# A change to a kernel

A Trainium2 kernel in raw Bass. Each change is traced through the code before it is run; then its result is given, and at the end why.

## The inputs

The reference program's inputs, by name, type and shape:

~~~text
x: float32 [32, 32, 256]
itok_B_0_7: int32 [32]
fside_8xS_0: float32 [8, 32]
L0_cond_weights: float32 [8, 32, 32]
L0_attn_W_qkv: float32 [256, 768]
L0_attn_b_qkv: float32 [768]
L0_attn_W_out: float32 [256, 256]
L0_attn_b_out: float32 [256]
L0_cond2_Wg: float32 [256, 1024]
L0_cond2_Wu: float32 [256, 1024]
L0_cond2_Wd: float32 [1024, 256]
L0_cond2_Ag: float32 [8, 256, 16]
L0_cond2_Bg: float32 [8, 16, 1024]
L0_cond2_Au: float32 [8, 256, 16]
L0_cond2_Bu: float32 [8, 16, 1024]
L0_cond2_Ad: float32 [8, 1024, 16]
L0_cond2_Bd: float32 [8, 16, 256]
L0_ffn_W1: float32 [1024, 256]
L0_ffn_W2: float32 [256, 1024]
L0_ffn_W3: float32 [1024, 256]
~~~

## The kernel

This version passes the check below. Parts that the changes do not touch are left out, as marked.

~~~python
from contextlib import ExitStack
import numpy as np
import concourse.bass as bass
from concourse import mybir
F32 = mybir.dt.float32
F32R = mybir.dt.float32r
BF16 = mybir.dt.bfloat16
I32 = mybir.dt.int32
ALU = mybir.AluOpType
ACT = mybir.ActivationFunctionType
AX = mybir.AxisListType
P = 128
B, T, D = 32, 32, 256
TOK = B * T
HALVES = 2
NG = TOK // P
HT = TOK // HALVES
BH = B // HALVES
SLOTS = P // T
GROUPS = BH // SLOTS
DC = D // P
NH, DH = 16, 16
PAIRS = P // (2 * DH)
QUADS = PAIRS // 2
QR = P // QUADS
TILES_S = DC * QUADS
TILES_Y = DC * SLOTS // 2
N, R = 8, 16
H = 1024
HC = H // P
SCALE = 1.0 / DH
MASKED = -1e30
LO_ROW = 32
BIAS_ROWS = LO_ROW + N
C_CAUSAL = 0
C_NROW = C_CAUSAL + T
C_NCOL = C_NROW + N
C_PCOL = C_NCOL + 1
C_PAR = C_PCOL + 1
C_FOUR = C_PAR + 2
C_ODD = C_FOUR + 4
C_SLOT = C_ODD + 2
C_COND = C_SLOT + SLOTS
C_FSIDE = C_COND + T * N
C_BIAS = C_FSIDE + T
C_END = C_BIAS + 4 * DC
B_Q, B_K, B_V, B_O = (C_BIAS + i * DC for i in range(4))
PACKED = ([DC * DC * P] * 5 + [(DC + 1) * 2 * P] * HC + [HC * P] * 3 + [DC * P] + [DC * 2 * P] * HC)
PACKED_AT = [sum(PACKED[:i]) for i in range(len(PACKED))]
P_A, P_GU, P_D0, P_AD, P_D1, P_BD, P_F = 4, 5, 5 + HC, 6 + HC, 7 + HC, 8 + HC, 9 + HC
W_Q, W_K, W_V, W_OUT, W_GU = 0, 1, 2, 3, 4
W_D = W_GU + HC
W_F = W_D + 2 * DC
BATCHES = W_F + HC
COLS = DC * DC * P
PLACES = 6
RING = PLACES * COLS
STAGES = 3
SOURCES = ([(PACKED_AT[n], 1, COLS) for n in range(W_GU)]
           + [(PACKED_AT[P_GU + m], 2, (DC + 1) * P) for m in range(HC)]
           + [(PACKED_AT[n] + k * COLS, 1, COLS) for n in (P_D0, P_D1) for k in range(2)]
           + [(PACKED_AT[P_F + m], 1, COLS) for m in range(HC)])
OUTS = [(0, 0, 0, HT), (0, 1, 0, HT), (1, 0, 0, HT), (1, 1, 0, HT // 2), (1, 1, HT // 2, HT)]
WARM_UP = 14
ALONE = 6
KEEP_WARM = 7
GU_ORDER = ([(s, m) for s in range(HALVES) for m in range(ALONE)]
            + [(s, m) for s in range(HALVES) for m in range(ALONE, HC)])
EARLY_BANKS = [
    ("xc", 0, 0, 0), ("xc", 0, 1, 1), ("k", 0, 0, 2), ("q", 0, 0, 3), ("k", 0, 1, 4),
    ("xc", 1, 0, 5), ("s", 0, 0, 6), ("s", 0, 1, 7), ("q", 0, 1, 0), ("xc", 1, 1, 1),
    ("s", 0, 2, 3), ("s", 0, 3, 2), ("k", 1, 0, 4), ("q", 1, 0, 0), ("v", 0, 0, 6),
    ("v", 0, 1, 5), ("s", 1, 0, 7), ("s", 1, 1, 1), ("k", 1, 1, 3), ("v", 1, 0, 0),
    ("y", 0, 0, 2), ("y", 0, 1, 4), ("q", 1, 1, 6), ("y", 0, 2, 5), ("y", 0, 3, 7),
    ("v", 1, 1, 1), ("o", 0, 0, 2), ("o", 0, 1, 4), ("s", 1, 2, 5), ("s", 1, 3, 7),
    ("z", 0, 0, 3), ("gate", 0, 0, 6), ("up", 0, 0, 2), ("y", 1, 0, 0), ("y", 1, 1, 4),
    ("gate", 0, 1, 1), ("up", 0, 1, 5), ("gate", 0, 2, 7), ("up", 0, 2, 3), ("y", 1, 2, 0),
    ("y", 1, 3, 4), ("o", 1, 0, 6), ("o", 1, 1, 1), ("gate", 0, 3, 2), ("up", 0, 3, 5),
    ("gate", 0, 4, 0), ("up", 0, 4, 4), ("z", 1, 0, 6), ("gate", 0, 5, 7), ("up", 0, 5, 3),
    ("zd", 0, 0, 1), ("gate", 1, 0, 2), ("up", 1, 0, 5), ("gate", 1, 1, 6), ("up", 1, 1, 0),
    ("gate", 1, 2, 7), ("up", 1, 2, 4), ("gate", 1, 3, 3), ("up", 1, 3, 2),
]
def psum_tiles():
    plan = [((name, s, m), bank) for name, s, m, bank in EARLY_BANKS]
    later = [(a, 1, m) for m in range(4, ALONE) for a in ("gate", "up")]
    later += [(a, s, m) for s in range(HALVES) for m in range(ALONE, HC) for a in ("gate", "up")]
    later += [(f"d{m}", s, 0) for m in range(DC) for s in range(HALVES)]
    later += [("fold", 0, 0), ("fold", 0, 1), ("fold", 0, 2)]
    plan += [(name, (6, 5, 0, 7, 3, 4, 2)[n % 7]) for n, name in enumerate(later)]
    plan += [(("fold", 0, 3), plan[-3][1])]
    last = [(a, s, m) for m in range(HC) for a in ("f1", "f3") for s in range(HALVES)]
    last += [("w2", j, 0) for j in range(len(OUTS))]
    bank_of = dict(plan)
    order = [bank_of[name] for name in [("fold", 0, 0), ("fold", 0, 1), ("fold", 0, 2), ("zd", 0, 0),
                                        ("d0", 0, 0), ("d0", 1, 0), ("d1", 0, 0), ("d1", 1, 0)]]
    plan += [(name, order[n % 8]) for n, name in enumerate(last)]
    held = [0] * 8
    tiles = {}
    for name, bank in plan:
        tiles[name] = (bank, held[bank])
        held[bank] += 1
    return tiles
TILES = psum_tiles()
FINAL_MATMUL = ([("q", 1, 1), ("k", 1, 1), ("v", 1, 1), ("o", 1, 1)] + [("up", 1, m) for m in range(HC)]
                + [("d0", 1, 0)] * 2 + [("d1", 1, 0)] * 2 + [("f3", 1, m) for m in range(HC)])
FF_ORDER = [(s, m) for m in range(HC) for s in range(HALVES)]
GATED = [("up", s, m) for s, m in GU_ORDER] + [("f3", s, m) for s, m in FF_ORDER]
ORDINAL = {name: n for n, name in enumerate(GATED)}
def build(nc, index, first, x_slots, w_stream, matrices, w2_t, x_feat, out):
    with ExitStack() as ctx:
        def sb(name, shape, dt=F32):
            return ctx.enter_context(nc.sbuf_tensor(name, shape, dt))
        def sem(name):
            return ctx.enter_context(nc.semaphore(name))
        const = sb("const", [P, C_END])
        index_i = sb("index_i", [P, NG + B], I32)
        index_f = sb("index_f", [P, NG + B])
        had = sb("had", [P, P], F32R)
        ones = sb("ones", [BIAS_ROWS, P], F32R)
        onehot_slot = sb("onehot_slot", [P, NG, N])
        onehot_n = sb("onehot_n", [P, B])
        fs_both = sb("fs_both", [BIAS_ROWS, T], F32R)
        fs_rows = sb("fs_rows", [BIAS_ROWS, T])
        adapter_row = sb("adapter_row", [P, 1])
        k_bias = sb("k_bias", [P, DC, 4])
        ident_bf = sb("ident_bf", [P, P], BF16)
        causal_bf = sb("causal_bf", [P, 16, T], BF16)
        row_max = sb("row_max", [P, HALVES, TILES_S, 16])
        row_sum = sb("row_sum", [P, HALVES, TILES_S, 16])
        row_inv = sb("row_inv", [P, HALVES, TILES_S, 16])
        resid = sb("resid", [P, DC, TOK])
        raw = sb("raw", [P, STAGES, COLS])
        tmp_a = sb("tmp_a", [P, 4, HT])
        tmp_b = sb("tmp_b", [P, 4, HT])
        w_hi = sb("w_hi", [P, RING], F32R)
        w_lo = sb("w_lo", [P, RING], F32R)
        with ExitStack() as folding:
            w2_fold = folding.enter_context(nc.sbuf_tensor("w2_fold", [P, 2, HC * D], F32))
        with ExitStack() as before_fold:
            a_down = before_fold.enter_context(nc.sbuf_tensor("a_down", [P, HC, B, R], F32))
        w2_hi = sb("w2_hi", [P, HC, D], F32R)
        w2_lo = sb("w2_lo", [P, HC, D], F32R)
        act_hi = sb("act_hi", [P, DC, TOK], F32R)
        act_lo = sb("act_lo", [P, DC, TOK], F32R)
        with ExitStack() as starting:
            def at_start(name, shape, dt=F32):
                return starting.enter_context(nc.sbuf_tensor(name, shape, dt))
            matrix = at_start("matrix", [P, 2 * P])
            cond_sel = at_start("cond_sel", [P, NG, T])
            warm = at_start("warm", [P, HT], BF16)
            ident_rows = at_start("ident_rows", [P, T])
        b_own = [sb("b_own0", [P, 2, 2 * HC, P]), sb("b_own1", [P, 1, 2 * HC, P])]
        with ExitStack() as after_attention:
            def afterwards(name, shape):
                return after_attention.enter_context(nc.sbuf_tensor(name, shape, F32))
            b_own.append(afterwards("b_own2", [P, 1, 2 * HC, P]))
            b_down = afterwards("b_down", [P, HALVES * 2, D])
            zd_slots = afterwards("zd_slots", [P, GROUPS, 2, 2 * T])
        aux_hi = sb("aux_hi", [P, DC, TOK], F32R)
        aux_lo = sb("aux_lo", [P, DC, TOK], F32R)
        with ExitStack() as second_half:
            z_second = second_half.enter_context(nc.sbuf_tensor("z_slots1", [P, GROUPS, 2, 2 * T], F32))
        a_in = sb("a_in", [P, HALVES, 2 * DC, BH, R])
        z_slots = [sb("z_slots0", [P, GROUPS, 2, 2 * T]), z_second]
        q_t, k_x, v_tok, prob, h_hi, h_lo = [], [], [], [], [], []
        for s in range(HALVES):
            with ExitStack() as early:
                def eb(name, shape, dt=F32):
                    return early.enter_context(nc.sbuf_tensor(f"{name}{s}", shape, dt))
                q_t.append(eb("q_t", [P, DC, HT]))
                k_x.append(eb("k_x", [P, DC, BH, 4, T]))
                v_tok.append(eb("v_tok", [P, GROUPS, D]))
                prob.append(eb("prob", [P, TILES_S, 16, T]))
            h_hi.append(sb(f"h_hi{s}", [P, HC, HT], F32R))
            h_lo.append(sb(f"h_lo{s}", [P, HC, HT], F32R))
        flat_k = [k[:, :, :, :, :].rearrange("p c b e t -> p (c b e t)") for k in k_x]
        prob_t = [k.rearrange("p (i r j q) -> p i r j q", i=TILES_S, j=2, q=T) for k in flat_k]
        x_slot = [k[:, 0:GROUPS * D].rearrange("p (g d) -> p g d", d=D) for k in flat_k]
        cond_prod = [k[:, 1024:2048].rearrange("p (g d n) -> p g d n", d=T, n=N) for k in flat_k]
        cond_all = const[:, C_COND:C_COND + T * N].rearrange("p (d n) -> p d n", n=N)
        cond_blk = prob[1][:, 0:2].rearrange("p i r k -> p (i r k)").rearrange("p (g j d) -> p g j d", j=SLOTS, d=T)
        fbias = w_hi[0:BIAS_ROWS, RING - TOK:RING].rearrange("p (b d) -> p b d", d=T)
        idx_slot = index_f[:, 0:NG]
        idx_row = index_f[:, NG:NG + B]
        parity = const[:, C_PAR:C_PAR + 2]
        slot_of_pair = const[:, C_ODD:C_ODD + 2]
        four = const[:, C_FOUR:C_FOUR + 4]
        banks = [ctx.enter_context(nc.psum_tensor(f"bank{i}", [P, HT], F32)) for i in range(8)]
        index_loaded = sem("index_loaded")
        const_loaded = sem("const_loaded")
        fs_loaded = sem("fs_loaded")
        row_made = sem("row_made")
        matrix_loaded = sem("matrix_loaded")
        x_loaded = [sem(f"x_loaded{s}") for s in range(HALVES)]
        resid_loaded = sem("resid_loaded")
        w2_loaded = sem("w2_loaded")
        raw_loaded = [sem(f"raw_loaded{j}") for j in range(STAGES)]
        w_hi_made = sem("w_hi_made")
        w_lo_first = sem("w_lo_first")
        w_lo_made = sem("w_lo_made")
        bank_full = [sem(f"bank_full{i}") for i in range(8)]
        bank_free = [sem(f"bank_free{i}") for i in range(8)]
        setup = sem("setup")
        ident_summed = sem("ident_summed")
        ident_made = sem("ident_made")
        causal_made = sem("causal_made")
        had_made = sem("had_made")
        ones_made = sem("ones_made")
        onehot_n_made = sem("onehot_n_made")
        fs_split = sem("fs_split")
        fbias_made = sem("fbias_made")
        warm_made = sem("warm_made")
        z_even = sem("z_even")
        zd_even = sem("zd_even")
        a_in_loaded = [sem(f"a_in_loaded{s}") for s in range(HALVES)]
        b_own_loaded = [sem(f"b_own_loaded{i}") for i in range(3)]
        b_down_loaded = sem("b_down_loaded")
        a_down_loaded = [sem(f"a_down_loaded{s}") for s in range(HALVES)]
        half_added = [sem(f"half_added{h}") for h in range(2)]
        zd_read = sem("zd_read")
        prod_cond = sem("prod_cond")
        sel_made = sem("sel_made")
        blk_made = sem("blk_made")
        k_bias_made = sem("k_bias_made")
        w2_raw_hi = sem("w2_raw_hi")
        w2_raw_split = sem("w2_raw_split")
        xc_hi_made = sem("xc_hi_made")
        butterfly = sem("butterfly")
        w2_hi_made = sem("w2_hi_made")
        w2_split = sem("w2_split")
        max_made = sem("max_made")
        exp_made = sem("exp_made")
        sum_made = sem("sum_made")
        inv_made = sem("inv_made")
        normed = sem("normed")
        turned = sem("turned")
        spread = sem("spread")
        prob_t_made = [[sem(f"prob_t_made{s}{c}") for c in range(DC)] for s in range(HALVES)]
        keys_first = sem("keys_first")
        y_even = sem("y_even")
        y_hi_made = sem("y_hi_made")
        y_split = sem("y_split")
        x1_hi_made = sem("x1_hi_made")
        x1_split = sem("x1_split")
        prod_hi_made = sem("prod_hi_made")
        prod_split = sem("prod_split")
        y2_hi_made = sem("y2_hi_made")
        out_made = sem("out_made")
        out_stored = sem("out_stored")
        def tile(name, s, m):
            return banks[TILES[name, s, m][0]]
        def wait_full(eng, name, s, m):
            bank, before = TILES[name, s, m]
            eng.wait_ge(bank_full[bank], before + 1)
        def full(ins, name, s, m):
            ins.then_inc(bank_full[TILES[name, s, m][0]], 1)
        def free(ins, name, s, m):
            ins.then_inc(bank_free[TILES[name, s, m][0]], 1)
        def wait_read(eng, name, s, m):
            bank, before = TILES[name, s, m]
            eng.wait_ge(bank_free[bank], before + 1)
        def wait_weights(eng, n):
            if n <= W_V:
                eng.wait_ge(w_lo_first, n + 1)
            else:
                eng.wait_ge(w_lo_made, n - W_V)
        def half(s):
            return slice(s * HT, (s + 1) * HT)
        def y_cols(s, i):
            return q_t[s][:, i // 2, :].rearrange("p (g j n) -> p j g n", g=GROUPS, j=SLOTS // 2)[:, i % 2]
        def y_part(s, i, h):
            return tile("y", s, i)[:, h * 2 * P:(h + 1) * 2 * P].rearrange("p (g n) -> p g n", g=GROUPS)
        def f32(ap):
            return ap.bitcast(F32)
        block = ctx.enter_context(nc.Block())
        @block.sync
        def _(sp):
            sp.dma_start(const[:, :], first).then_inc(const_loaded, 16)
            sp.dma_start(fs_rows[LO_ROW:BIAS_ROWS, :], first[0:N, C_FSIDE:C_FSIDE + T]).then_inc(fs_loaded, 16)
            def load_weights(n):
                if n >= STAGES:
                    wait_weights(sp, n - STAGES)
                at, runs, step = SOURCES[n]
                sp.dma_start(raw[:, n % STAGES, :].rearrange("p (a n) -> p a n", a=runs),
                             w_stream[:, at:at + runs * step].rearrange("p (a n) -> p a n", a=runs)[:, :, 0:COLS // runs])\
                  .then_inc(raw_loaded[n % STAGES], 16)
            def adapter_cols(n, blocks):
                return w_stream[:, PACKED_AT[n]:PACKED_AT[n] + PACKED[n]].rearrange("p (x n r) -> p x n r", x=blocks, n=N)
            def adapters(b0, n):
                _, values = nc.values_load_multi_w_load_instructions(
                    index_i[0:1, NG + b0:NG + b0 + n], engines=[mybir.EngineType.SP], min_val=0, max_val=N - 1,
                    skip_runtime_bounds_check_because="an adapter's index lies in 0 to N - 1, as the reference's gather needs")
                return values
            def load_a_in(s, adapter, b0, b1):
                for b in range(b0, b1):
                    sp.dma_start(a_in[:, s, :, b, :].unsqueeze(2),
                                 adapter_cols(P_A, 2 * DC)[:, :, bass.DynSlice(adapter[b], 1), :])\
                      .then_inc(a_in_loaded[s], 16)
            def load_b_own(i, q0, adapter, b0, n):
                for b in range(b0, b0 + n):
                    at = b // SLOTS % 2 * (P // 2) + b % SLOTS * R
                    blocks = w_stream[bass.DynSlice(adapter[b] * R, R), PACKED_AT[P_GU]:PACKED_AT[P_D0]]\
                        .rearrange("r (x k) -> r x k", x=2 * HC)
                    sp.dma_start(b_own[i][at:at + R, q0 + (b - b0) // (2 * SLOTS)], blocks[:, :, DC * P:])\
                      .then_inc(b_own_loaded[i], 16)
            def load_b_down():
                for b in range(B):
                    if b % 8 == 0:
                        adapter = adapters(b, 8)
                    at = b // SLOTS % 2 * (P // 2) + b % SLOTS * R
                    sp.dma_start(b_down[at:at + R, b // (2 * SLOTS)],
                                 w_stream[bass.DynSlice(adapter[b % 8] * R, R), PACKED_AT[P_BD]:PACKED_AT[P_F]])\
                      .then_inc(b_down_loaded, 16)
            def load_a_down(s, b0, b1):
                for b in range(b0, b1):
                    if b % 8 == 0:
                        adapter = adapters(b, 8)
                    sp.dma_start(a_down[:, :, b, :].unsqueeze(2),
                                 adapter_cols(P_AD, HC)[:, :, bass.DynSlice(adapter[b % 8], 1), :])\
                      .then_inc(a_down_loaded[s], 16)
            for n in range(STAGES):
                load_weights(n)
            sp.dma_start(matrix[:, :], matrices).then_inc(matrix_loaded, 16)
            sp.dma_start(resid[:, :, :], x_feat).then_inc(resid_loaded, 16)
            sp.wait_ge(index_loaded, 16)
            first_half, second_half = adapters(0, BH), adapters(BH, BH)
            load_a_in(0, first_half, 0, 8)
            load_weights(W_OUT)
            load_a_in(0, first_half, 8, BH)
            load_weights(W_GU)
            load_a_in(1, second_half, 0, BH)
            sp.wait_ge(had_made, 1)
            sp.wait_ge(ident_made, 1)
            sp.wait_ge(blk_made, HALVES)
            sp.wait_ge(xc_hi_made, DC + 1)
            load_b_own(0, 0, first_half, 0, BH)
            load_weights(W_GU + 1)
            load_weights(W_GU + 2)
            load_weights(W_GU + 3)
            load_a_down(0, 0, 8)
            load_weights(W_GU + 4)
            load_a_down(0, 8, BH)
            load_weights(W_GU + 5)
            load_b_own(1, 0, second_half, 0, BH // 2)
            wait_full(sp, "o", 1, 1)
            load_b_own(2, 0, second_half, BH // 2, BH // 2)
            load_weights(W_GU + 6)
            load_weights(W_GU + 7)
            load_a_down(1, BH, B)
            load_weights(W_D)
            load_b_down()
            for k in range(1, 2 * DC):
                load_weights(W_D + k)
            wait_read(sp, "up", 1, HC - 1)
            sp.dma_start(tmp_a[:, :, :], w2_t.rearrange("p (j n) -> p j n", j=4)).then_inc(w2_loaded, 16)
            for m in range(HC):
                load_weights(W_F + m)
            for j, (m, s, c0, c1) in enumerate(OUTS):
                sp.wait_ge(out_made, j + 1)
                sp.dma_start(out[m * P:(m + 1) * P, s * HT + c0:s * HT + c1], tmp_b[:, min(j, 3), c0:c1])\
                  .then_inc(out_stored, 16)
            sp.wait_ge(out_stored, len(OUTS) * 16)
        @block.tensor
        def _(pe):
            def claim(name, s, m):
                bank, before = TILES[name, s, m]
                if before:
                    pe.wait_ge(bank_free[bank], before)
                return banks[bank]
            def weights(n):
                wait_weights(pe, n)
                at = n % PLACES * COLS
                return w_hi[:, at:at + COLS], w_lo[:, at:at + COLS]
            def unit(w, u):
                return w[0][:, u * P:(u + 1) * P], w[1][:, u * P:(u + 1) * P]
            def both(tiles, w, xs, start, stop):
                last = []
                for ps, (x_hi, _) in zip(tiles, xs):
                    pe.matmul(ps[:, :], w[0], x_hi, start=start, stop=False)
                for ps, (_, x_lo) in zip(tiles, xs):
                    pe.matmul(ps[:, :], w[0], x_lo, start=False, stop=False)
                for ps, (x_hi, _) in zip(tiles, xs):
                    last.append(pe.matmul(ps[:, :], w[1], x_hi, start=False, stop=stop))
                return last
            def rows(hi, lo, c, ss=(0, 1)):
                return [(hi[:, c, half(s)], lo[:, c, half(s)]) for s in ss]
            def h_rows(k, ss=(0, 1)):
                return [(h_hi[s][:, k, :], h_lo[s][:, k, :]) for s in ss]
            def conditioned(s, c):
                ps = claim("xc", s, c)
                pe.wait_ge(blk_made, s + 1)
                pe.wait_ge(x_loaded[s], 16)
                for g in range(GROUPS):
                    pe.matmul(ps[:, g * P:(g + 1) * P], x_slot[s][:, g, c * P:(c + 1) * P],
                              cond_blk[:, s * GROUPS + g], start=(g == 0), stop=False, skip_group_check=True)
            def conditioned_bias(s, c):
                pe.wait_ge(ones_made, 1)
                pe.wait_ge(fbias_made, s + 1)
                full(pe.matmul(tile("xc", s, c)[:, :], ones[:, :], fbias[:, s * BH:(s + 1) * BH, :], start=False,
                               stop=True, skip_group_check=True), "xc", s, c)
            def projected(name, n, s, m):
                w = weights(n)
                ps = claim(name, s, m)
                for c in range(DC):
                    wait_read(pe, "xc", s, c)
                    last = both([ps], unit(w, m * DC + c), rows(act_hi, act_lo, c, [s]), c == 0, c == DC - 1)
                full(last[0], name, s, m)
            def query(s, m):
                projected("q", W_Q, s, m)
            def key(s, m):
                projected("k", W_K, s, m)
            def v(s, j):
                w = weights(W_V)
                for c in range(DC):
                    wait_read(pe, "xc", s, c)
                ps = claim("v", s, j)
                for g2 in range(2):
                    for c in range(DC):
                        at = s * HT + (2 * j + g2) * P
                        x_hi, x_lo = act_hi[:, c, at:at + P], act_lo[:, c, at:at + P]
                        wv = [a[:, c * D:(c + 1) * D] for a in w]
                        o = ps[:, g2 * D:(g2 + 1) * D]
                        pe.matmul(o, x_hi, wv[0], start=(c == 0), stop=False)
                        pe.matmul(o, x_hi, wv[1], start=False, stop=False)
                        last = pe.matmul(o, x_lo, wv[0], start=False, stop=(c == DC - 1))
                full(last, "v", s, j)
# ... lines 427 to 447 left out
            def fold(j):
                pe.wait_ge(had_made, 1)
                ps = claim("fold", 0, j)
                pe.wait_ge(w2_raw_split, j + 1)
                pe.matmul(ps[:, :], had[:, :], w2_hi[:, 2 * j:2 * j + 2, :], start=True, stop=False)
                full(pe.matmul(ps[:, :], had[:, :], w2_lo[:, 2 * j:2 * j + 2, :], start=False, stop=True),
                     "fold", 0, j)
# ... lines 455 to 472 left out
            def project(s, c, *ms):
                w = weights(W_OUT)
                pe.wait_ge(y_split, DC * s + c + 1)
                for m in ms:
                    ps = claim("o", s, m) if c == 0 else tile("o", s, m)
                    last = both([ps], unit(w, m * DC + c), rows(aux_hi, aux_lo, c, [s]), c == 0, c == DC - 1)
                    if c == DC - 1:
                        full(last[0], "o", s, m)
            def adapters_in(s):
                ps = claim("z", s, 0)
                pe.wait_ge(a_in_loaded[s], 16 * BH)
                for c in range(DC):
                    wait_read(pe, "o", s, c)
                    for a in range(2):
                        for q in range(2):
                            for h in range(2):
                                for e in range(2):
                                    b = (2 * q + h) * SLOTS + 2 * e
                                    at = s * HT + b * T
                                    last = pe.matmul(ps[64 * h + 32 * e:64 * h + 32 * e + 32,
                                                        (2 * a + q) * 2 * T:(2 * a + q + 1) * 2 * T],
                                                     a_in[:, s, a * DC + c, b:b + 2, :].rearrange("p b r -> p (b r)"),
                                                     resid[:, c, at:at + 2 * T],
                                                     start=(c == 0 and a == 0 and q == 0), stop=(c == DC - 1),
                                                     skip_group_check=True)
                full(last, "z", s, 0)
            def gate_up(m, *ss):
                w = weights(W_GU + m)
                for a, name in enumerate(("gate", "up")):
                    tiles = [claim(name, s, m) for s in ss]
                    for c in range(DC):
                        pe.wait_ge(x1_split, DC * ss[-1] + c + 1)
                        both(tiles, unit(w, a * DC + c), rows(act_hi, act_lo, c, ss), c == 0, c == DC - 1)
# ... lines 506 to 522 left out
            def own_rows(name, s, m, rows_, q):
                x = 2 * m + ("gate", "up").index(name)
                return b_own[0][rows_, q, x] if s == 0 else b_own[1 + q][rows_, 0, x]
            def own_z(name, s, rows_, q):
                return z_slots[s][rows_, 2 * ("gate", "up").index(name) + q]
            def gate_up_adapters(*pairs):
                for s in sorted({s for s, _ in pairs}):
                    pe.wait_ge(z_even, s + 1)
                    wait_read(pe, "z", s, 0)
                for s, m in pairs:
                    if s == 0:
                        pe.wait_ge(b_own_loaded[0], 16 * BH)
                    else:
                        pe.wait_ge(b_own_loaded[1], 16 * BH // 2)
                        pe.wait_ge(b_own_loaded[2], 16 * BH // 2)
                tiles = [(a, s, m) for s, m in pairs for a in ("gate", "up")]
                adapters_out(GU_ORDER.index(pairs[0]) // 2, tiles, own_rows, own_z, tiles)
            def down_adapters_in(*pairs):
                for s, m in pairs:
                    pe.wait_ge(a_down_loaded[s], 16 * BH)
                    wait_read(pe, "up", s, m)
                    n = ORDINAL["up", s, m]
                    ps = claim("zd", 0, 0)
                    for q in range(2):
                        for h in range(2):
                            for e in range(2):
                                b = (2 * q + h) * SLOTS + 2 * e
                                ins = pe.matmul(ps[64 * h + 32 * e:64 * h + 32 * e + 32,
                                                   (2 * s + q) * 2 * T:(2 * s + q + 1) * 2 * T],
                                                a_down[:, m, s * BH + b:s * BH + b + 2, :].rearrange("p b r -> p (b r)"),
                                                tmp_b[:, n % 4, b * T:(b + 2) * T], start=(n == 0 and q == 0),
                                                stop=True, skip_group_check=True)
# ... lines 555 to 618 left out
            for s, m in GU_ORDER[10::2]:
                for k in (m, m + 1):
                    gate_up(k, s)
                down_adapters_in(*GU_ORDER[GU_ORDER.index((s, m)) - 2:GU_ORDER.index((s, m))])
                gate_up_adapters((s, m), (s, m + 1))
            def down(m, k0, k1):
                tiles = [tile(f"d{m}", s, 0) for s in range(HALVES)]
                for k in range(k0, k1):
                    w = weights(W_D + 2 * m + k // 4)
                    pe.wait_ge(prod_split, ORDINAL["up", 1, k] + 1)
                    last = both(tiles, unit(w, k % 4), h_rows(k), k == 0, k == HC - 1)
                return last
# ... lines 631 to 675 left out
        def _(act):
            act.dma_start(index_i[:, :], index).then_inc(index_loaded, 16)
            for s in range(HALVES):
                act.dma_start(x_slot[s], x_slots[:, s * GROUPS:(s + 1) * GROUPS, :]).then_inc(x_loaded[s], 16)
            def split_weights(n):
                act.wait_ge(raw_loaded[n % STAGES], 16 * (n // STAGES + 1))
                at = n % PLACES * COLS
                if n >= PLACES:
                    wait_full(act, *FINAL_MATMUL[n - PLACES])
                act.activation(w_hi[:, at:at + COLS], raw[:, n % STAGES, :], ACT.Copy)\
                   .then_inc(w_hi_made, 1)
            def conditioned_hi(s, c):
                wait_full(act, "xc", s, c)
                act.activation(act_hi[:, c, half(s)], tile("xc", s, c)[:, :], ACT.Copy).then_inc(xc_hi_made, 1)
            def queries(s, m):
                wait_full(act, "q", s, m)
                free(act.activation(q_t[s][:, m, :], tile("q", s, m)[:, :], ACT.Identity,
                                    bias=const[:, B_Q + m:B_Q + m + 1]), "q", s, m)
# ... lines 694 to 704 left out
            def evacuate_v(s, j):
                wait_full(act, "v", s, j)
                free(act.activation(v_tok[s][:, 2 * j:2 * j + 2, :], tile("v", s, j)[:, :].rearrange(
                    "p (g d) -> p g d", g=2), ACT.Copy), "v", s, j)
            def exps(s, *tiles):
                for i in tiles:
                    wait_read(act, "s", s, i)
                    act.activation(prob[s][:, i], prob[s][:, i], ACT.Exp, scale=SCALE).then_inc(exp_made, 1)
            def spread_slots(s, *tiles):
                for i in tiles:
                    act.wait_ge(turned, TILES_S * s + i + 1)
                    act.activation(prob_t[s][:, i, :, 1], prob_t[s][:, i, :, 0], ACT.Copy,
                                   scale=slot_of_pair[:, 1:2]).then_inc(spread, 1)
            def even_heads(s, *tiles):
                for i in tiles:
                    wait_full(act, "y", s, i)
                    act.activation(y_cols(s, i), y_part(s, i, 0), ACT.Copy, scale=parity[:, 0:1])\
                       .then_inc(y_even, 1)
            def attention_hi(s, c):
                for i in range(2):
                    wait_read(act, "y", s, 2 * c + i)
                act.activation(aux_hi[:, c, half(s)], q_t[s][:, c, :], ACT.Identity,
                               bias=const[:, B_V + c:B_V + c + 1]).then_inc(y_hi_made, 1)
            def residual_hi(s, m):
                wait_read(act, "o", s, m)
                act.activation(act_hi[:, m, half(s)], resid[:, m, half(s)], ACT.Copy).then_inc(x1_hi_made, 1)
            def evacuate_fold(j):
                wait_full(act, "fold", 0, j)
                free(act.activation(w2_fold[:, 0, 2 * j * D:(2 * j + 2) * D], tile("fold", 0, j)[:, :], ACT.Copy),
                     "fold", 0, j)
            def product_hi(name, s, m, dst):
                wait_read(act, name, s, m)
                act.activation(dst, tmp_b[:, ORDINAL[name, s, m] % 4, :], ACT.Copy).then_inc(prod_hi_made, 1)
            def silu(n, name, s, m):
                if n >= 4:
                    wait_read(act, *GATED[n - 4])
                wait_full(act, name, s, m)
                free(act.activation(tmp_a[:, n % 4, :], tile(name, s, m)[:, :], ACT.Silu), name, s, m)
            def gate(s, m):
                silu(GU_ORDER.index((s, m)), "gate", s, m)
            def hidden_hi(s, m):
                product_hi("up", s, m, h_hi[s][:, m, :])
            def fold_raw_hi(*js):
                act.wait_ge(w2_loaded, 16)
                for j in js:
                    act.activation(w2_hi[:, 2 * j:2 * j + 2, :].rearrange("p k d -> p (k d)"), tmp_a[:, j, :],
                                   ACT.Copy).then_inc(w2_raw_hi, 1)
            def fold_hi(j):
                act.wait_ge(butterfly, 6)
                act.activation(w2_hi[:, 2 * j:2 * j + 2, :].rearrange("p k d -> p (k d)"),
                               w2_fold[:, 1, 2 * j * D:(2 * j + 2) * D], ACT.Copy)\
                   .then_inc(w2_hi_made, 1)
# ... lines 757 to 854 left out
        def _(dve):
            dve.memset(warm[:, :], 0.0).then_inc(warm_made, 1)
            dve.wait_ge(index_loaded, 16)
            dve.tensor_copy(index_f[:, :], index_i[:, :]).then_inc(setup, 1)
            dve.wait_ge(const_loaded, 16)
            dve.wait_ge(setup, 1)
            dve.tensor_tensor(onehot_slot[:, :, :], idx_slot.unsqueeze(2).to_broadcast([P, NG, N]),
                              const[:, C_NROW:C_NROW + N].unsqueeze(1).to_broadcast([P, NG, N]),
                              ALU.is_equal).then_inc(setup, 1)
            def condition_product(s):
                dve.wait_ge(setup, 2)
                dve.tensor_tensor(cond_prod[s], cond_all.unsqueeze(1).to_broadcast([P, GROUPS, T, N]),
                                  onehot_slot[:, s * GROUPS:(s + 1) * GROUPS, :].unsqueeze(2)
                                  .to_broadcast([P, GROUPS, T, N]), ALU.mult).then_inc(prod_cond, 1)
            def batch_onehots():
                dve.wait_ge(setup, 1)
                dve.wait_ge(row_made, 2)
                dve.tensor_scalar(onehot_n[0:2 * LO_ROW, :], idx_row[0:2 * LO_ROW], adapter_row[0:2 * LO_ROW, :], None,
                                  ALU.is_equal).then_inc(onehot_n_made, 1)
            def condition_sum(s):
                dve.wait_ge(prod_cond, s + 1)
                dve.tensor_reduce(cond_sel[:, s * GROUPS:(s + 1) * GROUPS], cond_prod[s], AX.X, ALU.add)\
                   .then_inc(sel_made, 1)
            def condition_blocks(s):
                g = slice(s * GROUPS, (s + 1) * GROUPS)
                dve.wait_ge(sel_made, s + 1)
                dve.tensor_tensor(cond_blk[:, g], cond_sel[:, g].unsqueeze(2)
                                  .to_broadcast([P, GROUPS, SLOTS, T]),
                                  const[:, C_SLOT:C_SLOT + SLOTS].unsqueeze(1).unsqueeze(3)
                                  .to_broadcast([P, GROUPS, SLOTS, T]), ALU.mult).then_inc(blk_made, 1)
            def condition_bias(s):
                b = slice(s * BH, (s + 1) * BH)
                dve.wait_ge(onehot_n_made, 1)
                dve.wait_ge(fs_split, 4)
                dve.tensor_tensor(fbias[:, b], onehot_n[0:BIAS_ROWS, b].unsqueeze(2).to_broadcast([BIAS_ROWS, BH, T]),
                                  f32(fs_both[:, :]).unsqueeze(1).to_broadcast([BIAS_ROWS, BH, T]), ALU.mult)\
                   .then_inc(fbias_made, 1)
            def weights_lo(n):
                at = n % PLACES * COLS
                dve.wait_ge(w_hi_made, n + 1)
                dve.tensor_tensor(w_lo[:, at:at + COLS], raw[:, n % STAGES, :], f32(w_hi[:, at:at + COLS]),
                                  ALU.subtract).then_inc(w_lo_first, 1)
            def conditioned_lo(s, c):
                dve.wait_ge(xc_hi_made, DC * s + c + 1)
                free(dve.tensor_tensor(act_lo[:, c, half(s)], tile("xc", s, c)[:, :],
                                       f32(act_hi[:, c, half(s)]), ALU.subtract), "xc", s, c)
# ... lines 901 to 912 left out
            def keys(s, m, *heads):
                dve.wait_ge(k_bias_made, 1)
                dve.wait_ge(keys_first, m + 1)
                ps = tile("k", 0, m)[:, :].rearrange("p (b t) -> p b t", t=T)
                for e in heads:
                    last = dve.tensor_scalar(k_x[0][:, m, :, e], ps, four[:, e:e + 1],
                                             k_bias[:, m, e:e + 1], ALU.mult, ALU.add)
                free(last, "k", 0, m)
            def maxima(s, *tiles):
                for i in tiles:
                    wait_full(dve, "s", s, i)
                    ps = tile("s", s, i)[:, :].rearrange("p (r k) -> p r k", k=T)
                    dve.tensor_reduce(row_max[:, s, i, :], ps, AX.X, ALU.max).then_inc(max_made, 1)
            def less_maxima(s, *tiles):
                for i in tiles:
                    dve.wait_ge(max_made, TILES_S * s + i + 1)
                    ps = tile("s", s, i)[:, :].rearrange("p (r k) -> p r k", k=T)
                    free(dve.tensor_tensor(prob[s][:, i], ps, row_max[:, s, i, :].unsqueeze(2)
                                           .to_broadcast([P, 16, T]), ALU.subtract), "s", s, i)
            def sums(s, *tiles):
                for i in tiles:
                    dve.wait_ge(exp_made, TILES_S * s + i + 1)
                    dve.tensor_reduce(row_sum[:, s, i, :], prob[s][:, i], AX.X, ALU.add).then_inc(sum_made, 1)
            def inverses(s, *tiles):
                for i in tiles:
                    dve.wait_ge(sum_made, TILES_S * s + i + 1)
                    dve.reciprocal(row_inv[:, s, i, :], row_sum[:, s, i, :]).then_inc(inv_made, 1)
            def turn(s, *tiles):
                for i in tiles:
                    wait_full(dve, "s", s, QUADS * (i // QUADS + 1) - 1)
                    dve.wait_ge(normed, TILES_S * s + i + 1)
                    dve.transpose(prob_t[s][:, i, :, 0], prob[s][:, i]).then_inc(turned, 1)
            def odd_heads(s, *tiles):
                for i in tiles:
                    dve.wait_ge(y_even, TILES_Y * s + i + 1)
                    free(dve.scalar_tensor_tensor(out=y_cols(s, i), in0=y_part(s, i, 1),
                                                  scalar=parity[:, 1:2], in1=y_cols(s, i),
                                                  op0=ALU.mult, op1=ALU.add), "y", s, i)
            def attention_lo(s, c):
                dve.wait_ge(y_hi_made, DC * s + c + 1)
                dve.scalar_tensor_tensor(out=aux_lo[:, c, half(s)], in0=q_t[s][:, c, :],
                                         scalar=const[:, B_V + c:B_V + c + 1],
                                         in1=f32(aux_hi[:, c, half(s)]), op0=ALU.add,
                                         op1=ALU.subtract).then_inc(y_split, 1)
            def first_residual(s, m):
                dve.wait_ge(resid_loaded, 16)
                wait_full(dve, "o", s, m)
                free(dve.scalar_tensor_tensor(out=resid[:, m, half(s)], in0=tile("o", s, m)[:, :],
                                              scalar=const[:, B_O + m:B_O + m + 1],
                                              in1=resid[:, m, half(s)], op0=ALU.add, op1=ALU.add), "o", s, m)
            def residual_lo(s, m):
                dve.wait_ge(x1_hi_made, DC * s + m + 1)
                dve.tensor_tensor(act_lo[:, m, half(s)], resid[:, m, half(s)],
                                  f32(act_hi[:, m, half(s)]), ALU.subtract).then_inc(x1_split, 1)
            def slot_free(name, s, m):
                n = ORDINAL[name, s, m]
                if n >= 4:
                    dve.wait_ge(prod_split, n - 3)
                if 4 <= n < len(GU_ORDER) + 3:
                    dve.wait_ge(zd_read, n - 3)
                elif n == len(GU_ORDER) + 3:
                    wait_full(dve, "zd", 0, 0)
            def butterflies(stage, t):
                if stage == 0 and t == 0:
                    for j in range(4):
                        wait_read(dve, "fold", 0, j)
                if stage:
                    dve.wait_ge(butterfly, 2 * stage)
                w = D << stage
                a, b = (w2_fold[:, (stage + x) % 2].rearrange("p (u t w) -> p t u w", t=2, w=w) for x in range(2))
                dve.tensor_tensor(b[:, t], a[:, 0], a[:, 1], ALU.subtract if t else ALU.add)\
                    .then_inc(butterfly, 1)
# ... lines 985 to 994 left out
            def slot_adapters(s):
                own_slots("z", s, z_slots[s], z_even)
            def gated(silus, gate, name, s, m):
                slot_free(name, s, m)
                wait_read(dve, gate, s, m)
                wait_full(dve, name, s, m)
                free(dve.tensor_tensor(tmp_b[:, ORDINAL[name, s, m] % 4, :], tile(name, s, m)[:, :],
                                       tmp_a[:, silus % 4, :], ALU.mult), name, s, m)
            def hidden(s, m):
                gated(GU_ORDER.index((s, m)), "gate", "up", s, m)
            condition_product(0)
            batch_onehots()
# ... lines 1007 to 1020 left out
            keys(0, 1, 2, 3)
            maxima(0, 0, 1)
            less_maxima(0, 0)
            conditioned_lo(1, 0)
            less_maxima(0, 1)
            conditioned_lo(1, 1)
            maxima(0, 2)
            less_maxima(0, 2)
            sums(0, 0)
            inverses(0, 0)
            sums(0, 1)
            maxima(0, 3)
            inverses(0, 1)
            sums(0, 2)
            less_maxima(0, 3)
            inverses(0, 2)
            turn(0, 0)
            sums(0, 3)
            inverses(0, 3)
            turn(0, 1, 2)
            maxima(1, 0)
            turn(0, 3)
            less_maxima(1, 0)
            maxima(1, 1)
            less_maxima(1, 1)
            odd_heads(0, 0, 1)
            sums(1, 0)
            attention_lo(0, 0)
            odd_heads(0, 2)
            inverses(1, 0)
            odd_heads(0, 3)
            sums(1, 1)
            attention_lo(0, 1)
            inverses(1, 1)
            turn(1, 0)
            first_residual(0, 0)
            first_residual(0, 1)
            residual_lo(0, 0)
            residual_lo(0, 1)
            turn(1, 1)
            maxima(1, 2, 3)
            less_maxima(1, 2, 3)
            sums(1, 2)
            inverses(1, 2)
            slot_adapters(0)
            sums(1, 3)
            odd_heads(1, 0)
            inverses(1, 3)
            turn(1, 2)
            odd_heads(1, 1)
            turn(1, 3)
            hidden(0, 0)
            attention_lo(1, 0)
            hidden(0, 1)
            odd_heads(1, 2, 3)
            attention_lo(1, 1)
            first_residual(1, 0)
            residual_lo(1, 0)
            hidden(0, 2)
            first_residual(1, 1)
            hidden(0, 3)
            residual_lo(1, 1)
            slot_adapters(1)
            hidden(0, 4)
            hidden(0, 5)
            for s, m in GU_ORDER[ALONE:]:
                hidden(s, m)
            own_slots("zd", 0, zd_slots, zd_even)
            def outputs_lo(m):
                for s in range(HALVES):
                    dve.wait_ge(y2_hi_made, HALVES * m + s + 1)
                    free(dve.tensor_tensor(act_lo[:, m, half(s)], tile(f"d{m}", s, 0)[:, :],
                                           f32(act_hi[:, m, half(s)]), ALU.subtract), f"d{m}", s, 0)
            outputs_lo(0)
            butterflies(0, 0)
            butterflies(0, 1)
            outputs_lo(1)
            butterflies(1, 0)
            butterflies(1, 1)
            for m in range(HC):
                for s in range(HALVES):
                    gated(2 * HC + 2 * m + s, "f1", "f3", s, m)
                if m == 0:
                    butterflies(2, 0)
                    butterflies(2, 1)
            for j, (m, s, c0, c1) in enumerate(OUTS):
                wait_full(dve, "w2", j, 0)
                dve.tensor_tensor(tmp_b[:, min(j, 3), c0:c1], tile("w2", j, 0)[:, c0:c1],
                                  resid[:, m, s * HT + c0:s * HT + c1], ALU.add).then_inc(out_made, 1)
        @block.gpsimd
        def _(pool):
            def weights_lo(n):
                at = n % PLACES * COLS
                pool.wait_ge(w_hi_made, n + 1)
                pool.tensor_tensor(w_lo[:, at:at + COLS], raw[:, n % STAGES, :], f32(w_hi[:, at:at + COLS]),
                                   ALU.subtract).then_inc(w_lo_made, 1)
            pool.memset(f32(ones[:, :]), 1.0).then_inc(ones_made, 1)
            pool.memset(f32(fs_both[:, :]), 0.0).then_inc(fs_split, 1)
            pool.wait_ge(const_loaded, 16)
            pool.wait_ge(fs_split, 1)
            pool.tensor_copy(adapter_row[0:LO_ROW, :], const[0:LO_ROW, C_PCOL:C_PCOL + 1]).then_inc(row_made, 1)
            pool.tensor_scalar(adapter_row[LO_ROW:2 * LO_ROW, :], const[LO_ROW:2 * LO_ROW, C_PCOL:C_PCOL + 1],
                               float(LO_ROW), None, ALU.subtract).then_inc(row_made, 1)
            pool.wait_ge(row_made, 2)
            pool.tensor_copy(fs_both[0:N, :], const[0:N, C_FSIDE:C_FSIDE + T]).then_inc(fs_split, 1)
            pool.wait_ge(fs_split, 2)
            pool.wait_ge(fs_loaded, 16)
            pool.tensor_copy(fs_both[LO_ROW:BIAS_ROWS, :], fs_rows[LO_ROW:BIAS_ROWS, :]).then_inc(fs_split, 1)
            pool.wait_ge(fs_split, 3)
            pool.tensor_tensor(fs_both[LO_ROW:BIAS_ROWS, :], fs_rows[LO_ROW:BIAS_ROWS, :],
                               f32(fs_both[LO_ROW:BIAS_ROWS, :]), ALU.subtract).then_inc(fs_split, 1)
            def normalised(s, *tiles):
                for i in tiles:
                    pool.wait_ge(inv_made, TILES_S * s + i + 1)
                    pool.tensor_tensor(prob[s][:, i], prob[s][:, i], row_inv[:, s, i, :].unsqueeze(2)
                                       .to_broadcast([P, 16, T]), ALU.mult).then_inc(normed, 1)
            def spread_first(s, *tiles):
                for i in tiles:
                    pool.wait_ge(spread, TILES_S * s + i + 1)
                    pool.tensor_tensor(prob_t[s][:, i, :, 0], prob_t[s][:, i, :, 0],
                                       slot_of_pair[:, 0:1].unsqueeze(2).to_broadcast([P, 16, T]),
                                       ALU.mult).then_inc(prob_t_made[s][i // QUADS], 1)
            def product_lo(name, s, m, hi, lo):
                n = ORDINAL[name, s, m]
                pool.wait_ge(prod_hi_made, n + 1)
                pool.tensor_tensor(lo, tmp_b[:, n % 4, :], f32(hi), ALU.subtract).then_inc(prod_split, 1)
            def hidden_lo(s, m):
                product_lo("up", s, m, h_hi[s][:, m, :], h_lo[s][:, m, :])
            def fold_raw_lo(*js):
                for j in js:
                    pool.wait_ge(w2_raw_hi, j + 1)
                    hi, lo = (t[:, 2 * j:2 * j + 2, :].rearrange("p k d -> p (k d)") for t in (w2_hi, w2_lo))
                    pool.tensor_tensor(lo, tmp_a[:, j, :], f32(hi), ALU.subtract).then_inc(w2_raw_split, 1)
            pool.wait_ge(fbias_made, 2)
            weights_lo(W_OUT)
            weights_lo(W_GU)
            normalised(0, 0, 1, 2)
            spread_first(0, 0)
            normalised(0, 3)
            spread_first(0, 1, 2, 3)
            normalised(1, 0, 1)
            spread_first(1, 0, 1)
            weights_lo(W_GU + 1)
            weights_lo(W_GU + 2)
            normalised(1, 2, 3)
            weights_lo(W_GU + 3)
            spread_first(1, 2, 3)
            hidden_lo(0, 0)
            hidden_lo(0, 1)
            weights_lo(W_GU + 4)
            weights_lo(W_GU + 5)
            hidden_lo(0, 2)
            hidden_lo(0, 3)
            hidden_lo(0, 4)
            hidden_lo(0, 5)
            def fold_lo(j):
                pool.wait_ge(w2_hi_made, j + 1)
                hi, lo = (t[:, 2 * j:2 * j + 2, :].rearrange("p k d -> p (k d)") for t in (w2_hi, w2_lo))
                pool.tensor_tensor(lo, w2_fold[:, 1, 2 * j * D:(2 * j + 2) * D], f32(hi), ALU.subtract)\
                    .then_inc(w2_split, 1)
            for m in range(0, ALONE, 2):
                for k in (m, m + 1):
                    hidden_lo(1, k)
                for k in (m, m + 1):
                    weights_lo(W_GU + ALONE + k)
            for s in range(HALVES):
                for m in range(ALONE, HC):
                    hidden_lo(s, m)
            fold_raw_lo(0, 1, 2, 3)
            weights_lo(W_F)
            weights_lo(W_F + 1)
            for m in range(HC):
                if m + 2 < HC:
                    weights_lo(W_F + m + 2)
                for s in range(HALVES):
                    product_lo("f3", s, m, h_hi[s][:, m, :], h_lo[s][:, m, :])
                if 1 <= m <= 4:
                    fold_lo(m - 1)
def first_array(cond_w, fside, b_qkv, b_out):
    p = np.arange(P)
    f = np.zeros((P, C_END), np.float32)
    f[:, C_CAUSAL:C_CAUSAL + T] = np.where(np.arange(T)[None, :] > (p % T)[:, None], MASKED, 0.0)
    f[:, C_NROW:C_NROW + N] = np.arange(N)
    f[:, C_NCOL] = p // R
    f[:, C_PCOL] = p
    f[:, C_PAR] = (p // DH) % 2 == 0
    f[:, C_PAR + 1] = (p // DH) % 2 == 1
    f[:, C_FOUR:C_FOUR + 4] = (p // DH)[:, None] % 4 == np.arange(4)
    f[:, C_ODD:C_ODD + 2] = (p // T)[:, None] % 2 == np.arange(2)
    f[:, C_SLOT:C_SLOT + SLOTS] = (p // T)[:, None] == np.arange(SLOTS)
    f[:, C_COND:C_COND + T * N] = np.tile(cond_w.transpose(1, 2, 0).reshape(T, T * N), (SLOTS, 1))
    f[0:N, C_FSIDE:C_FSIDE + T] = fside
    f[:, C_BIAS:] = np.concatenate([b_qkv, b_out]).reshape(4 * DC, P).T
    return f
def shape_matrices():
    p = np.arange(P)
    bits = np.array([[bin(i & j).count("1") for j in p] for i in p])
    return np.concatenate([np.where(bits % 2, -1.0, 1.0) / 32.0, np.eye(P)], axis=1).astype(np.float32)
def pack_weights(w_qkv, w_out, wg, wu, wd, ag, bg, au, bu, ad, bd, w1, w3):
    def k(w, m0, m1):
        return [w[c:c + P, m0:m1] for c in range(0, w.shape[0], P)]
    def flat_a(a):
        return a.transpose(1, 0, 2).reshape(a.shape[1], N * R)
    def flat_b(b):
        return b.reshape(N * R, b.shape[2])
# ... lines 1226 to 1239 left out
def kernel(x, itok_B_0_7, fside_8xS_0, L0_cond_weights, L0_attn_W_qkv, L0_attn_b_qkv, L0_attn_W_out,
           L0_attn_b_out, L0_cond2_Wg, L0_cond2_Wu, L0_cond2_Wd, L0_cond2_Ag, L0_cond2_Bg, L0_cond2_Au,
           L0_cond2_Bu, L0_cond2_Ad, L0_cond2_Bd, L0_ffn_W1, L0_ffn_W2, L0_ffn_W3):
    import concourse.bacc as bacc
    from concourse.bass_utils import run_bass_kernel_spmd
    x, index = np.asarray(x), np.asarray(itok_B_0_7)
    arrays = {
        "index": np.concatenate([np.repeat(index.reshape(NG, SLOTS).T, T, axis=0), np.tile(index, (P, 1))],
                                axis=1),
        "first": first_array(*[np.asarray(a) for a in (L0_cond_weights, fside_8xS_0, L0_attn_b_qkv,
                                                       L0_attn_b_out)]),
        "x_slots": x.reshape(NG, P, D).transpose(1, 0, 2),
        "w_stream": pack_weights(*[np.asarray(a) for a in (
            L0_attn_W_qkv, L0_attn_W_out, L0_cond2_Wg, L0_cond2_Wu, L0_cond2_Wd, L0_cond2_Ag, L0_cond2_Bg,
            L0_cond2_Au, L0_cond2_Bu, L0_cond2_Ad, L0_cond2_Bd, L0_ffn_W1, L0_ffn_W3)]),
# ... lines 1255 to 1260 left out
    for name in arrays:
        a = arrays[name] = np.ascontiguousarray(arrays[name])
        args.append(nc.dram_tensor(name, a.shape, mybir.dt.from_np(a.dtype), kind="ExternalInput").ap())
    args.append(nc.dram_tensor("out_feat", (D, TOK), F32, kind="ExternalOutput").ap())
# ... lines 1265 to 1268 left out
~~~

## The check

Each version is built for the chip and then run in the instruction-level simulator with its race detector on. The run must end, and the outputs must be finite and agree with the reference within bounds. A version can fail by a data race, a semaphore race, a deadlock, NaN or inf, wrong values, a read of memory that it has not written, or a refusal by the build. The simulator fills memory that was never written with NaN and refuses most reads of bytes that still belong to an earlier tile. The race detector takes semaphore waits and drains, with what follows from them, as order. Queue order serves between TensorE's matmuls and transposes, except in the row-tile case below; on another engine it does not order a compute instruction's write after an earlier compute instruction's read, whatever the distance. It also counts as data races, when nothing orders them, two engines on one PSUM bank and 32-partition quadrant, reads included; two matmuls from different row tiles of one tiling mode into one bank and quadrant; and two Pool instructions in which different Q7 cores both read or both write the same 16 partitions, the cores being counted from each operand's start partition. A wait on an engine's compute instruction covers its earlier compute instructions. Most reads of SBUF or PSUM bytes last written under another tensor's name are refused, padding included.

## Change 1, to the kernel above

~~~diff
--- before.py
+++ after.py
@@ -138,6 +138,8 @@
             w2_fold = folding.enter_context(nc.sbuf_tensor("w2_fold", [P, 2, HC * D], F32))
         with ExitStack() as before_fold:
             a_down = before_fold.enter_context(nc.sbuf_tensor("a_down", [P, HC, B, R], F32))
+        with ExitStack() as raws:
+            a_raw = raws.enter_context(nc.sbuf_tensor('a_raw', [P, 2 * DC, N, R], F32))
         w2_hi = sb("w2_hi", [P, HC, D], F32R)
         w2_lo = sb("w2_lo", [P, HC, D], F32R)
         act_hi = sb("act_hi", [P, DC, TOK], F32R)
@@ -218,6 +220,7 @@
         a_down_loaded = [sem(f"a_down_loaded{s}") for s in range(HALVES)]
         half_added = [sem(f"half_added{h}") for h in range(2)]
         zd_read = sem("zd_read")
+        a_raw_loaded = sem("a_raw_loaded")
         prod_cond = sem("prod_cond")
         sel_made = sem("sel_made")
         blk_made = sem("blk_made")
@@ -324,9 +327,8 @@
             sp.dma_start(resid[:, :, :], x_feat).then_inc(resid_loaded, 16)
             sp.wait_ge(index_loaded, 16)
             first_half, second_half = adapters(0, BH), adapters(BH, BH)
-            load_a_in(0, first_half, 0, 8)
+            sp.dma_start(a_raw[:, :, :, :], w_stream[:, PACKED_AT[P_A]:PACKED_AT[P_A] + COLS].rearrange('p (x n r) -> p x n r', x=2 * DC, n=N)).then_inc(a_raw_loaded, 16)
             load_weights(W_OUT)
-            load_a_in(0, first_half, 8, BH)
             load_weights(W_GU)
             load_a_in(1, second_half, 0, BH)
             sp.wait_ge(had_made, 1)
@@ -1115,6 +1117,14 @@
                 pool.tensor_tensor(w_lo[:, at:at + COLS], raw[:, n % STAGES, :], f32(w_hi[:, at:at + COLS]),
                                    ALU.subtract).then_inc(w_lo_made, 1)
             pool.memset(f32(ones[:, :]), 1.0).then_inc(ones_made, 1)
+            pool.wait_ge(index_loaded, 16)
+            pool.wait_ge(a_raw_loaded, 16)
+            _, own = nc.values_load_multi_w_load_instructions(
+                    index_i[0:1, NG:NG + 16], engines=[mybir.EngineType.Pool], min_val=0, max_val=N - 1,
+                    skip_runtime_bounds_check_because="an adapter's index lies in 0 to N - 1, as the reference's gather needs")
+            for b in range(BH):
+                last = pool.tensor_copy(a_in[:, 0, :, b, :], a_raw[:, :, bass.DynSlice(own[b], 1), :].rearrange("p x o r -> p x (o r)"))
+            last.then_inc(a_in_loaded[0], 16 * 16)
             pool.memset(f32(fs_both[:, :]), 0.0).then_inc(fs_split, 1)
             pool.wait_ge(const_loaded, 16)
             pool.wait_ge(fs_split, 1)
~~~

### Trace

1. The diff, hunk by hunk.
 - Allocation: `a_raw`, [P, 4, 8, 16] F32, inside its own `with ExitStack() as raws`, closed at once, just before `w2_hi`.
 - Semaphore: `a_raw_loaded` is new.
 - Sync queue: `load_a_in(0, first_half, 0, 8)` and `load_a_in(0, first_half, 8, BH)` go. One DMA from `w_stream` at `PACKED_AT[P_A]` into `a_raw` comes, adding 16 to `a_raw_loaded`.
 - Pool queue: after the `ones` memset come two waits, a load of 16 indices, 16 `tensor_copy` into `a_in[:, 0, :, b, :]`, and `last.then_inc(a_in_loaded[0], 16 * 16)`. The `fs_both` memset and the rest follow.

2. Bytes of `a_raw`. Its size is 4*8*16*4 = 2048 B per partition. Each of `folding`, `before_fold` and `raws` closes immediately, so all start at one base X. `w2_fold` is 2*2048*4 = 16384 B, `a_down` is 8*32*16*4 = 16384 B, and `w2_hi` and `w2_lo` are 8192 B each. So `a_raw` covers X to X+2048, which is exactly `a_down[:, 0]` and the first quarter of `w2_hi` (k = 0 and 1). The peak does not grow.

3. Who writes X..X+2048 before `a_raw` is read? Printed writers under other names are `load_a_down`, `fold_raw_hi`, `evacuate_fold`, `butterflies` and `fold_hi`. `load_a_down` sits later on the sync queue, behind several waits; the fold writers begin with `w2_loaded`, raised only after the up projections. At the Pool copies the last writer is the new DMA, under the name `a_raw`, and `pool.wait_ge(a_raw_loaded, 16)` is the full count of a single DMA.

4. Can `load_a_down(0, 0, 8)` overwrite `a_raw` while Pool still reads it? The sync queue waits for `xc_hi_made >= DC + 1` = 3 first.
 - The third increment is made by `conditioned_hi(s, c)` on ACT, after `wait_full(act, "xc", s, c)`.
 - That bank count comes from `conditioned_bias`, behind `pe.wait_ge(fbias_made, s + 1)`.
 - `fbias_made` comes from DVE after `dve.wait_ge(fs_split, 4)`.
 - All four `fs_split` increments are Pool instructions placed after the 16 copies.
 A wait on an engine's compute instruction covers its earlier compute instructions, so the copies are done before any `a_down` DMA. The same chain, through `a_raw_loaded`, puts the first DMA's write before the second's. `w2_hi` is later still, behind the matmuls that waited on `a_in_loaded[0]`.

5. Reads of `a_down` after that: does a byte still carry the name `a_raw`? `down_adapters_in` with m = 0 reads b 0..15 for s = 0 and 16..31 for s = 1, each after `a_down_loaded[s] >= 256`, and those loads rewrite every `m` of those `b`. None stays stale.

6. Source range and shapes. `PACKED[4]` is DC*DC*P = 512 and COLS is 512, the range that `adapter_cols(P_A, 2 * DC)` takes. The split x=4, n=8, r=16 gives 512. For one copy the destination is [128, 4, 16]; the source is [128, 4, 1, 16] merged to [128, 4, 16], where `o` has step 16 and count 1 and `r` step 1. First trip b = 0: `own[0]` comes from `index_i[0, NG]`; b = 7: NG+7; last b = 15: NG+15. `adapters(0, BH)` reads the same cells. The values lie in 0..7, so the furthest slice starts at 112 of 128 in each x block. F32 to F32 keeps values.

7. Legality on Pool. Both operands are in SBUF, start at partition 0 and span 128 partitions, with dynamic offset in a free dimension only. By the Trainium skill's GPSIMD page, core k serves its own 16 partitions, so no copy reads what another core wrote. The 16 copies write disjoint bytes and only read `a_raw`. The neighbours, the `ones` and `fs_both` memsets, touch other tensors and also start at partition 0, so no pairing of different cores arises.

8. Index read. The index load follows `pool.wait_ge(index_loaded, 16)`, the full count of the ACT DMA that fills `index_i`. The printed code never rewrites `index_i`. DVE and the sync queue only read it.

9. Does `a_in_loaded[0]` still mean what its waiter expects? `adapters_in(0)` waits for 16 * BH = 256. The only increment is now one step of 256 from the last copy, which covers the fifteen before it. The semaphore goes 0 to 256 with a single source. Whether the builder accepts a single step of 256 on a compute instruction is not shown; the skill's rules put compute increments at 1 and do not give a field width. The same total was reached before through DMAs. This remains a small open risk.

10. Bytes of `a_in[:, 0]`: is a neighbour under them? `z_slots1` is 4*2*64*4 = 2048 B at the base of `a_in`, thus over the start of `a_in[:, 0]` (4096 B). It is filled from the z(1) tile; its writer `own_slots` is partly left out. PE completes z(1) after z(0) on its in-order queue, and z(0) waited for the copies, so the overlay write follows both Pool's write and PE's read. The `after_attention` tensors (8192+4096+2048 = 14336 B) lie under `aux_hi` and `aux_lo` (16384 B) and do not reach `a_in`.

11. Cycle? Pool now stops at `a_raw_loaded` before `row_made` and `fs_split`, on which DVE and PE depend. The DMA is behind `load_weights(0..2)`, which wait for nothing as n < 3, two more DMAs, and `index_loaded`, given by ACT's first DMA. No Pool, DVE or PE work is needed. `load_weights(W_OUT)`, which waits for `w_lo_first >= 1`, comes after the new DMA. Hence no loop forms; Pool merely starts later.

12. Removed blocks: the two `load_a_in` calls carried no waits, so no wait vanished with them; their increments of `a_in_loaded[0]` are replaced by the last copy's step of 256 (step 9). `load_a_in(1, ...)` still fills `a_in[:, 1]` and raises `a_in_loaded[1]` to 256. `first_half` is still used by `load_b_own`.

13. Weighing. No certain fault appeared. The riskiest access is the Pool read of `a_raw` beneath the later `a_down` DMAs; `sp.wait_ge(xc_hi_made, DC + 1)` closes it through `fs_split`. What remains is builder acceptance of the 256 step and of a register-held offset in a Pool copy. The expected result is a pass.

Verdict before the run: it passes the check (chance of passing: 77 in 100).

### Result

The version passed the check.

## Why change 1 passed

A near version was refused by the build:

~~~text
AssertionError: ran out of SBUF while allocating tensor prob1 (dt.float32[128, 4, 16, 32]); need 8192B, have 7904B (base=221440, top=229344)
  line 1274, in kernel: build(nc, *args)
  line 174, in build: prob.append(eb("prob", [P, TILES_S, 16, T]))
  line 170, in eb: return early.enter_context(nc.sbuf_tensor(f"{name}{s}", shape, dt))
~~~

From that version to this one:

~~~diff
--- before.py
+++ after.py
@@ -139,4 +139,6 @@
         with ExitStack() as before_fold:
             a_down = before_fold.enter_context(nc.sbuf_tensor("a_down", [P, HC, B, R], F32))
+        with ExitStack() as raws:
+            a_raw = raws.enter_context(nc.sbuf_tensor('a_raw', [P, 2 * DC, N, R], F32))
         w2_hi = sb("w2_hi", [P, HC, D], F32R)
         w2_lo = sb("w2_lo", [P, HC, D], F32R)
@@ -162,5 +164,4 @@
             z_second = second_half.enter_context(nc.sbuf_tensor("z_slots1", [P, GROUPS, 2, 2 * T], F32))
         a_in = sb("a_in", [P, HALVES, 2 * DC, BH, R])
-        a_raw = sb('a_raw', [P, 2 * DC, N, R])
         z_slots = [sb("z_slots0", [P, GROUPS, 2, 2 * T]), z_second]
         q_t, k_x, v_tok, prob, h_hi, h_lo = [], [], [], [], [], []
~~~

The place most likely to break is the memory of `a_raw`. It takes 4 * 8 * 16 * 4 = 2048 B per partition. Its own closed `with ExitStack() as raws:` starts it at the base of `a_down`, so it lies under `a_down[:, 0]` and the start of `w2_hi` and adds nothing to the peak.

The near version kept it as `sb('a_raw', ...)` to the end. `prob1` then needed 8192 B and had 7904 B, 288 B short. Without those 2048 B there are 9952 B, which leaves 1760 B.

The overlay is safe because the code orders the reuse. `load_a_down` comes after `sp.wait_ge(xc_hi_made, DC + 1)`. Every `conditioned_hi` waits for an `xc` bank, that bank for `fbias_made`, and `fbias_made` for `dve.wait_ge(fs_split, 4)`. All four `fs_split` increments follow the 16 Pool copies. The check's statement says that a wait on an engine's compute instruction covers its earlier compute instructions. So the copies have finished reading `a_raw` before an `a_down` DMA starts.

Both full counts hold: `pool.wait_ge(a_raw_loaded, 16)` covers the one DMA, and the last copy adds 16 * 16 = 256, which is the 16 * BH that `adapters_in(0)` awaits. Safety on a chip is not run.

The trace in hindsight. Step 4 decided the case, with the chain from `xc_hi_made` back through `fs_split` to the copies; step 2 gave the placement that the near version lacked, though it formed no total and so did not see that only 1760 B remain after `prob1`. The pass settles the open doubts of steps 9 and 13: the builder takes a compute increment of 256 and a register-held offset in a Pool copy. Step 10 rested in part on the left-out body of `own_slots` and on the left-out calls of `adapters_in`, whose body is printed. Step 7 looked only at neighbours that start at partition 0; the later write to `adapter_row[LO_ROW:2 * LO_ROW, :]` starts at 32, and `pool.wait_ge(fs_split, 1)` stands between it and the copies.

To carry over. When a staging tensor is added to a nearly full SBUF, check whether it lives in its own closed stack or to the end. If it is overlaid, follow the waits from the first write of the tensor above it back to the last read of the staging tensor.
